# A change to a kernel

A Trainium2 kernel in raw Bass. Each change is traced through the code before it is run; then its result is given, and at the end why.

## The kernel

This version passes the check below. Parts that the changes do not touch are left out, as marked.

~~~python
import concourse.bass as bass
from concourse import mybir
import numpy as np
from collections import namedtuple
from contextlib import ExitStack, contextmanager
F32 = mybir.dt.float32
I32 = mybir.dt.int32
ALU = mybir.AluOpType
ACT = mybir.ActivationFunctionType
AX = mybir.AxisListType
MAX_OVER_PARTITIONS = bass.bass_isa.ReduceOp.max
P = 128
F = 128
H = 4
C = F // H
HID = 2 * F
ED = 32
R = 8
T = 8
STACK = P // 32
GE = T * P
RING = 8
HALF = 4
UNIT = 4
SLACK = 64
TABS = 4
INNER_AT = 2
APART = 6
WEIGHTS_FIRST = -7
LAST_APART = 4
NORMED_AT = 14
PAIRS = T // 2
SPAN = 24
KEYS = SPAN * R
# ... lines 35 to 37 left out
TAB = AS + 2 * H
# ... lines 39 to 41 left out
SLOPE = 0.2
SPREAD = 20.0
BIG = 3.0e38
# ... lines 45 to 50 stand in the diff
    nbatch += 1 - nbatch % 2
    nt = nbatch * nb
    ng = -(-e // (GE * HALF)) * HALF
    return Shapes(n, e, nt, nt * P, nt * P + P, ng, nb, nbatch, nb * P, units_of(n, e, nt, ng))
def units_of(n, e, nt, ng):
# ... lines 56 to 60 left out
    units, first, at = [], 0, -APART
    for u, m in enumerate(sizes):
        end = (first + m) * P
        after = ng - 1 if end >= n else min(ng - 1, -(-(end + SLACK) * e // (n * GE)) - 1)
        at = max(after, at + APART)
# ... lines 66 to 68 left out
def mlp_units(sh):
    units = list(sh.units)
    if len(units) > 1:
        units[-1] = units[-1]._replace(at=max(units[-1].after, units[-2].at + LAST_APART))
    placed, tab, late = [], 0, False
    for unit, one, two in zip(units, units[1:] + [None], units[2:] + [None] * 2):
        joined = one.at + 7 if one else 0
        late = late or two is None or joined + 3 > two.at + 2 or two.at + 2 >= sh.NG or joined <= unit.at + NORMED_AT
# ... lines 77 to 86 stand in the diff
    need = np.zeros(sh.NG, np.float32)
    for unit in sh.units:
        need[unit.after + 1:] = (unit.first + unit.tiles) * P
    return need
def wait(eng, sem, value):
    if isinstance(value, int) and value <= 0:
        return
    eng.wait_ge(sem, value)
# ... lines 95 to 98 left out
def sweep(eng, sh, stages):
    def at(n, parity):
        for fn, lag in stages:
# ... lines 102 to 110 left out
    if max(lag for _, lag in stages) == 1:
# ... lines 112 to 114 left out
        self.nc, self.ctx, self.sh, self.ins, self.out = nc, ctx, sh, ins, out
        self.phases = 0
        def sb(name, shape, dt=F32):
            return ctx.enter_context(nc.sbuf_tensor(name, shape, dt))
        self.x = sb("x_nodes", [P, sh.NT, F])
        self.acc = sb("acc_t", [P, 2, max(sh.NW, (RING_TILES * P + SPAN) * R // 2)])
        self.den = self.acc[0:1 + H, 1, :]
        self.ring = self.acc[:, :, :].rearrange("p a c -> p (a c)")
# ... lines 123 to 128 left out
        self.ident = sb("ident", [P, P])
# ... lines 130 to 134 left out
        self.rel_w = sb("rel_w", [P, R, F])
# ... lines 136 to 150 left out
def phase(net, names, *rings):
# ... lines 152 to 161 left out
    with ExitStack() as ctx:
        def sb(name, shape, dt=F32):
            return ctx.enter_context(nc.sbuf_tensor(name + tag, shape, dt))
        def ps(name, shape):
            return ctx.enter_context(nc.psum_tensor(name + tag, shape, F32))
        scope = namedtuple("Scope", ["sb", "ps", "block"] + list(sems))
        with nc.Block() as block:
            yield scope(sb, ps, block, **sems)
    nc.clear_and_free_semaphores(handles)
    nc.all_engine_barrier()
def tiled(ap, n, width):
    return ap.unsqueeze(2).broadcast_to([P, n, width])
def over_tiles(ap, n, width):
    return ap.unsqueeze(1).broadcast_to([P, n, width])
def quads(sh):
    return [slice(t, min(t + UNIT, sh.NT)) for t in range(0, sh.NT, UNIT)]
def first_tables(net):
    nc, sh, a = net.nc, net.sh, net.ins
# ... lines 180 to 183 left out
    with phase(net, names, ["x_in"], len(parts), ["stored"], TABS) as s:
        lw = s.sb("lin_w", [P, 3, F])
# ... lines 186 to 205 left out
        xt = s.sb("xt", [P, 2, UNIT, P])
        tab = s.sb("tab", [P, TABS, UNIT, TAB])
# ... lines 208 to 210 left out
        work = s.sb("work", [P, sh.NT, H])
        px = [s.ps(f"px{k}", [P, UNIT, P]) for k in range(2)]
# ... lines 213 to 218 left out
        def _(sp):
            with nc.allow_non_contiguous_dma(reason="small weights, once"):
# ... lines 221 to 230 left out
                ]:
                    sp.dma_start(to, of).then_inc(s.weights_in, 16)
# ... lines 233 to 239 left out
                ]:
                    sp.dma_start(to, of).then_inc(s.rest_in, 16)
            sp.wait_ge(s.zero_done, 1)
            sp.dma_start(net.adc_table[sh.NP:sh.NW, :], zeros[:, :]).then_inc(s.zero_stored, 16)
            for u, tiles in enumerate(parts):
                sp.wait_ge(s.tab_done, u + 1)
                sp.dma_start(table[:, tiles, :], tab[:, u % TABS, 0:tiles.stop - tiles.start, :]).then_inc(s.stored[u % TABS], 16)
# ... lines 247 to 250 left out
        def _(act):
            act.dma_start(net.ident[:, :], a["ident"]).then_inc(s.x_in[0], 16)
# ... lines 253 to 256 left out
            for u, tiles in enumerate(parts):
# ... lines 258 to 260 left out
                nc.scalar.copy(xt[:, u % 2, 0:m, :], px[u % 2][:, 0:m, :]).then_inc(s.xt_ready, 1)
        @s.block.tensor
        def _(pe):
            def turn(u):
                pe.wait_ge(s.x_in[u], 16 if u else 32)
                wait(pe, s.xt_ready, u - 1)
# ... lines 267 to 269 left out
            def multiply(u):
                pe.wait_ge(s.xt_ready, u + 1)
                wait(pe, s.evacuated, u - 1)
                for t in range(parts[u].stop - parts[u].start):
                    end = nc.tensor.matmul(ph[u % 2][:, t, 0:TAB], xt[:, u % 2, t, :], net.gat_w[0][:, :], start=True, stop=True)
                end.then_inc(s.product, 1)
# ... lines 276 to 298 left out
        def _(dve):
# ... lines 300 to 304 left out
            def evacuate(u):
# ... lines 306 to 309 left out
                nc.vector.tensor_tensor(tab[:, k, 0:m, :], ph[u % 2][:, 0:m, 0:TAB], over_tiles(net.gat_row[:, 0, :], m, TAB), ALU.add).then_inc(s.evacuated, 1)
# ... lines 311 to 407 left out
def segment_max(net, keep_self):
    nc, sh, a = net.nc, net.sh, net.ins
    names = ["started", "loaded", "gathered", "spread_over", "head_done", "c_done", "sp_passed",
             "pool_passed", "dve_passed"]
    with phase(net, names) as s:
# ... lines 413 to 419 left out
        work = s.sb("work", [P, sh.NT, H])
# ... lines 421 to 461 left out
        def _(dve):
            def body():
# ... lines 464 to 487 left out
                nc.vector.tensor_tensor(work[:, :, :], most[:, :, :], net.adc[:, :, 0:H], ALU.add)
                dve.drain()
                nc.vector.scalar_tensor_tensor(net.adc[:, :, H:2 * H], work[:, :, :], SLOPE, work[:, :, :], ALU.mult, ALU.max)
                dve.drain().then_inc(s.c_done, 1)
            where_wide(dve, body)
# ... lines 493 to 499 stand in the diff
            if begins(unit, lag) == step:
                fn(unit)
def steps_of(sh, stages, pieces):
    ends = [sh.NG + lag for _, lag in stages] + [begins(unit, lag) + 1 for _, lag in pieces for unit in sh.units]
    return range(max(ends + [0]))
def drive(sh, stages, pieces):
    for step in steps_of(sh, stages, pieces):
        for stage, lag in stages:
            if 0 <= step - lag < sh.NG:
                stage(step - lag)
        run_units(sh, step, pieces)
def weave(sh, parts):
    stages, pieces = ([(fn, lag) for fn, lag, unit in parts if unit == by_unit] for by_unit in (False, True))
    for step in steps_of(sh, stages, pieces):
        for fn, lag, by_unit in parts:
# ... lines 515 to 519 left out
    for unit in sh.units:
# ... lines 521 to 529 left out
def pick(eng, net, fast, slow, flag=None):
# ... lines 531 to 541 left out
def columns(unit):
    return slice(unit.first * P, (unit.first + unit.tiles) * P)
# ... lines 544 to 549 left out
def unit_moments(nc, six, buf, m):
    for t in range(m):
        nc.vector.bn_stats(six[:, t, :], buf[:, t, :])
def variances(nc, six, work, m):
    dve = nc.vector
    pairs = work[:, 0:2, :].rearrange("p a t -> p (a t)").rearrange("p (t a) -> p t a", a=2)
    square, var = work[:, 2, 0:m], work[:, 3, 0:m]
    for t in range(m):
        dve.bn_aggr(pairs[:, t, :], six[:, t, :])
    dve.drain()
    dve.tensor_scalar(var, pairs[:, 0:m, 1], EPS, None, ALU.add)
    dve.drain()
    dve.reciprocal(square, var)
def refine(nc, scale, shift, work, m):
    dve = nc.vector
    pairs = work[:, 0:2, :].rearrange("p a t -> p (a t)").rearrange("p (t a) -> p t a", a=2)
    square, var = work[:, 2, 0:m], work[:, 3, 0:m]
    dve.tensor_tensor(square, scale[:, 0:m], scale[:, 0:m], ALU.mult)
    dve.drain()
    dve.scalar_tensor_tensor(square, square, -0.5, var, ALU.mult, ALU.mult)
    dve.drain()
    dve.scalar_tensor_tensor(scale[:, 0:m], square, 1.5, scale[:, 0:m], ALU.add, ALU.mult)
    dve.drain()
    dve.scalar_tensor_tensor(shift[:, 0:m], pairs[:, 0:m, 0], -1.0, scale[:, 0:m], ALU.mult, ALU.mult)
def gat_pass(net, layer):
    nc, sh, a = net.nc, net.sh, net.ins
# ... lines 576 to 580 left out
    with phase(net, names, ["gathered"], RING, ["operands_in", "hot_stored"], HALF) as s:
# ... lines 582 to 585 left out
        hot = s.sb("hot", [P, HALF, T, P])
# ... lines 587 to 592 left out
        six = s.sb("six", [P, UNIT, 6])
        work = s.sb("work", [P, 4, UNIT])
        scale = s.sb("scale", [P, UNIT])
        shift = s.sb("shift", [P, UNIT])
# ... lines 597 to 603 left out
        else:
# ... lines 605 to 607 left out
            xt = s.sb("xt", [P, UNIT, P])
            tab = s.sb("tab", [P, 2, UNIT, HID])
            pair_base = s.sb("pair_base", [P, sh.NG, PAIRS], I32)
            caps = s.sb("caps", [1, sh.NG * PAIRS])
            lead = s.sb("lead", [P, sh.NG, PAIRS])
# ... lines 613 to 616 left out
        p_sum = s.ps("p_sum", [P, 512])
# ... lines 618 to 632 left out
        def _(sp):
            def load(n):
# ... lines 635 to 637 left out
                wait(sp, s.turned_onehot, n - HALF + 1)
                wait(sp, s.adc_gathered, n - HALF + 1)
                first = window(sp, net, n)
                sp.dma_start(drow[:, half, :], a["dst_rows"][n:n + 1, :].rearrange("g e -> (g e)").partition_broadcast(P)).then_inc(s.operands_in[half], 16)
                sp.dma_start(adw[:, half, :], net.adc_table[bass.ds(first, P), :]).then_inc(s.operands_in[half], 16)
            def store_hot(n):
                half = n % HALF
                sp.wait_ge(s.onehot, n + 1)
                sp.dma_start(net.hot_table[n:n + 1, :, :].rearrange("g p e -> p (g e)"), hot[:, half, :, :].rearrange("p t e -> p (t e)")).then_inc(s.hot_stored[half], 16)
            def store_table(unit):
                sp.wait_ge(s.tab_done, unit.u + 1)
                sp.dma_start(table[:, tiles_of(unit), :], tab[:, unit.u % 2, 0:unit.tiles, :]).then_inc(stored[unit.u % 2], 16)
# ... lines 650 to 652 left out
            def load_slow(g):
# ... lines 654 to 656 left out
                sp.wait_ge(s.added, (g + 1) * sh.NT)
                sp.sem_inc(s.sp_passed, 1)
            sp.dma_start(net.adc_table[0:sh.NP, :].rearrange("(t p) c -> p t c", p=P), net.adc[:, :, :]).then_inc(s.adc_stored, 16)
            pieces = [(store_out if last else store_table, 9 + HALF)]
# ... lines 661 to 668 left out
            def fast():
                drive(sh, [(load, 0)] + ([] if last else [(store_hot, HALF - 1)]), pieces)
                if not last:
                    for k in range(HALF):
                        wait(sp, s.hot_stored[k], 16 * len(range(k, sh.NG, HALF)))
# ... lines 674 to 678 left out
            for k in range(2):
                wait(sp, stored[k], 16 * len(sh.units[k::2]))
# ... lines 681 to 703 left out
        def _(dve):
# ... lines 705 to 734 left out
            def weigh(n):
                dve.wait_ge(s.weights_ready, n + 1)
                hr = rows[:, n % RING, :, 0:F].rearrange("p t (h c) -> p t h c", c=C)
                wt = p_weight[:, n % 2, :, :].unsqueeze(3).broadcast_to([P, T, H, C])
                nc.vector.tensor_tensor(hr, hr, wt, ALU.mult).then_inc(s.messages, 1)
            def add(n):
                first = window(dve, net, n)
                dve.wait_ge(s.sums_turned, n + 1)
                part, dpart = net.acc[:, 0, bass.ds(first, P)], net.den[:, bass.ds(first, P)]
# ... lines 744 to 746 left out
            def divide(unit):
                m, tiles = unit.tiles, tiles_of(unit)
                dve.wait_ge(s.node_sums, unit.u + 1)
                if last:
                    own = by_head(net.h_self[:, tiles, :])
# ... lines 752 to 776 left out
            def factors(unit):
# ... lines 778 to 780 left out
            def residual(unit):
                m, tiles = unit.tiles, tiles_of(unit)
                dve.wait_ge(s.inner_normed, unit.u + 1)
                nc.vector.tensor_tensor(o[:, 0:m, :], o[:, 0:m, :], over_tiles(p_vec[:, 1, :], m, F), ALU.mult)
                dve.drain()
                nc.vector.tensor_tensor(o[:, 0:m, :], o[:, 0:m, :], over_tiles(p_vec[:, 2, :], m, F), ALU.add)
                dve.drain()
                nc.vector.scalar_tensor_tensor(net.x[:, tiles, :], o[:, 0:m, :], 0.0, net.x[:, tiles, :], ALU.max, ALU.add)
                dve.drain()
                unit_moments(nc, six, net.x[:, tiles, :], m)
                dve.drain()
                variances(nc, six, work, m)
                dve.drain().then_inc(s.variance, 1)
# ... lines 794 to 797 left out
            def evacuate(unit):
# ... lines 799 to 810 left out
            def slow_window(v, k):
# ... lines 812 to 828 left out
                part, dpart = net.acc[:, 0, bass.ds(k * P, P)], net.den[:, bass.ds(k * P, P)]
# ... lines 830 to 877 left out
            pieces = [(divide, 4), (factors, 5)]
# ... lines 879 to 886 left out
        def _(act):
# ... lines 888 to 894 left out
            def copy_sums(n):
                act.wait_ge(s.summed, n + 1)
                wait(act, s.sums_turned, n - 1)
                nc.scalar.copy(sums[:, n % 2, :], p_sum[:, 0:SUMS]).then_inc(s.sums_copied, 1)
            def root(unit):
                act.wait_ge(s.variance, (2 if last else 1) * unit.u + 1)
                nc.scalar.activation(scale[:, 0:unit.tiles], work[:, 2, 0:unit.tiles], ACT.Sqrt).then_inc(s.rooted, 1)
            def inner_normalise(unit):
                act.wait_ge(s.factors, 2 * unit.u + 1)
# ... lines 904 to 906 left out
            def outer_root(unit):
                act.wait_ge(s.variance, 2 * unit.u + 2)
                nc.scalar.activation(scale[:, 0:unit.tiles], work[:, 2, 0:unit.tiles], ACT.Sqrt).then_inc(s.rooted, 1)
            def normalise(unit):
                act.wait_ge(s.factors, 2 * unit.u + 2 if last else unit.u + 1)
# ... lines 912 to 915 left out
            def copy_x(unit):
                act.wait_ge(s.x_turned, unit.u + 1)
                nc.scalar.copy(xt[:, 0:unit.tiles, :], pa[:, 0:unit.tiles, :]).then_inc(s.xt_ready, 1)
            def slow_window(v, k):
# ... lines 920 to 925 left out
                nc.scalar.copy(sums[:, 0, :], p_sum[:, 0:SUMS]).then_inc(s.sums_copied, 1)
            if last:
                act.wait_ge(s.self_logits, 1)
                nc.scalar.activation(e[:, :, :], e[:, :, :], ACT.Exp).then_inc(s.self_weights, 1)
                pieces = [(root, 4), (inner_normalise, 5), (outer_root, 6), (normalise, 7)]
            else:
                pieces = [(root, 4), (normalise, 5), (copy_x, 6)]
# ... lines 933 to 939 left out
        def _(pe):
            def spread_adc(n):
                k, half = n % 2, n % HALF
                pe.wait_ge(s.turned_onehot, n + 1)
                pe.wait_ge(s.operands_in[half], (n // HALF + 1) * 32)
# ... lines 945 to 954 left out
            def turn(n):
# ... lines 956 to 958 left out
                nc.tensor.transpose(p_turn[0:1 + H, P:2 * P], sums[:, n % 2, ONE:SUMS], net.ident[:, :]).then_inc(s.sums_turned, 1)
            def turn_sums(unit, fast):
                pe.wait_ge(s.added, all_added(unit, fast))
                wait(pe, s.normed if last else s.tab_done, unit.u)
                for t in range(unit.tiles):
                    cols = slice((unit.first + t) * P, (unit.first + t + 1) * P)
# ... lines 965 to 967 left out
            def turn_x(unit):
                pe.wait_ge(s.normed, unit.u + 1)
                for t in range(unit.tiles):
                    end = nc.tensor.transpose(pa[:, t, :], net.x[:, unit.first + t, :], net.ident[:, :])
                end.then_inc(s.x_turned, 1)
            def multiply(unit):
                pe.wait_ge(s.xt_ready, unit.u + 1)
                for t in range(unit.tiles):
                    end = nc.tensor.matmul(ph[t // 2][:, t % 2, :], xt[:, t, :], w1x[:, :], start=True, stop=True)
                end.then_inc(s.node_product, 1)
            def slow_window(v, k):
# ... lines 979 to 988 left out
                nc.tensor.transpose(p_turn[0:1 + H, P:2 * P], sums[:, 0, ONE:SUMS], net.ident[:, :]).then_inc(s.sums_turned, 1)
            def pieces(fast):
# ... lines 991 to 997 left out
            if not last:
                pe.wait_ge(s.w_done, 1)
                pe.wait_ge(s.far_ready, 1)
                nc.tensor.matmul(p_node[0][0:1, 0:P], far[:, 0:1], net.ident[:, :], start=True, stop=True).then_inc(s.far_row, 1)
            pe.wait_ge(s.always, 1)
            pick(pe, net, fast, slow)
# ... lines 1004 to 1010 stand in the diff
    with phase(net, names, ["gathered"], RING) as s:
        idx = s.sb("idx", [P, T], I32)
        dsts = s.sb("dsts", [P, T], I32)
# ... lines 1014 to 1016 left out
        hot = s.sb("hot", [P, HALF, T, KEYS])
        types_i = s.sb("types_i", [P, sh.NG, T], I32)
        types = s.sb("types", [P, sh.NG, T])
        key = s.sb("key", [P, sh.NG, T])
        pair_base = s.sb("pair_base", [P, sh.NG, PAIRS], I32)
        lead = s.sb("lead", [P, sh.NG, PAIRS])
        ring_row = s.sb("ring_row", [1, 3, sh.NG * PAIRS])
        ring_i = s.sb("ring_i", [1, sh.NG * PAIRS], I32)
        keys = s.sb("keys", [P, KEYS])
        mask = s.sb("mask", [P, T, R])
        gate = s.sb("gate", [P, 2, T])
        lw = s.sb("lw", [P, F])
        six = s.sb("six", [P, UNIT, 6])
        work = s.sb("work", [P, 4, UNIT])
# ... lines 1031 to 1036 stand in the diff
        most_all = s.sb("most_all", [P, 2 * H])
        spread_all = s.sb("spread_all", [1, H + 1])
        bounds = s.sb("bounds", [P, sh.NT, H])
        p_sum = [s.ps(f"p_sum{k}", [P, 2, 2 * P]) for k in range(2)]
        p_keys = s.ps("p_keys", [P, KEYS])
# ... lines 1042 to 1051 stand in the diff
                sp.dma_start(idx[:, :], a["src_cols"][bass.ds(g, 1), :, :].rearrange("g p t -> p (g t)")).then_inc(s.index_in, 16)
                sp.dma_start(dsts[:, :], a["dst_cols"][bass.ds(g, 1), :, :].rearrange("g p t -> p (g t)")).then_inc(s.index_in, 16)
                sp.dma_start(kinds_i[:, :], a["type_all"][:, bass.ds(g, 1), :].rearrange("p g t -> p (g t)")).then_inc(s.index_in, 16)
                sp.wait_ge(s.added, (g + 1) * sh.NT)
                sp.sem_inc(s.sp_passed, 1)
            def store(unit):
                sp.wait_ge(s.tab_done, unit.u + 1)
                sp.dma_start(table[:, tiles_of(unit), :], tab[:, unit.u % 2, 0:unit.tiles, :]).then_inc(stored[unit.u % 2], 16)
# ... lines 1060 to 1062 left out
            sp.dma_start(lw[:, :], a["L2_gnn_loop_weight"]).then_inc(s.weights_in, 16)
# ... lines 1064 to 1069 left out
            for k in range(2):
                wait(sp, stored[k], 16 * len(sh.units[k::2]))
        @s.block.gpsimd
        def _(pool):
# ... lines 1074 to 1080 left out
            def gather_slow(g):
                pool.wait_ge(s.index_in, (g + 1) * 48)
                pool.sem_inc(s.pool_passed, 1)
                for t in range(T):
                    pool.indirect_dma_start(
                        out=rows[:, 0, t, :], out_offset=None, in_=net.gated_table[:, :],
                        in_offset=bass.IndirectOffsetOnAxis(ap=idx[:, t:t + 1], axis=0),
# ... lines 1088 to 1093 stand in the diff
            pool.wait_ge(s.bound, 1)
            nc.gpsimd.partition_all_reduce(most_all[:, :], most[:, :], P, MAX_OVER_PARTITIONS).then_inc(s.bound_all, 1)
        @s.block.vector
        def _(dve):
            def gated(kinds, slot):
                nc.vector.tensor_tensor(mask[:, :, :], tiled(kinds, T, R), over_tiles(p_keys[:, 0:R], T, R), ALU.is_equal)
                dve.drain()
                nc.vector.tensor_tensor(mask[:, :, :], mask[:, :, :], rows[:, slot, :, F:GATED], ALU.mult)
# ... lines 1102 to 1113 stand in the diff
                    if w % 2 == 0:
                        dve.wait_ge(s.summed, 2 * n + w // 2 + 1)
                    part = net.ring[:, bass.ds(at[w], KEYS)]
                    nc.vector.tensor_tensor(part, part, p_sum[w // 2][:, w % 2, 0:KEYS], ALU.add)
# ... lines 1118 to 1120 left out
            def close(unit):
                for t in range(unit.first, unit.first + unit.tiles):
                    if t and t % RING_TILES == 0:
                        nc.vector.tensor_tensor(net.ring[:, 0:KEYS], net.ring[:, 0:KEYS], net.ring[:, MARGIN:MARGIN + KEYS], ALU.add)
                        dve.drain()
                        nc.vector.memset(net.ring[:, MARGIN:MARGIN + KEYS], 0.0)
                dve.drain().then_inc(s.closed, 1)
# ... lines 1128 to 1144 stand in the diff
                dve.drain().then_inc(s.factors, 1)
            def evacuate(unit):
                m, k = unit.tiles, unit.u % 2
                dve.wait_ge(s.tab_product, unit.u + 1)
                wait(dve, stored[unit.u % 2], 16 * (unit.u // 2))
                wait(dve, s.kept, unit.u - 1)
                for t in range(0, m, 2):
                    some = slice(t, min(t + 2, m))
                    nc.vector.tensor_tensor(tab[:, k, some, :], ph[t // 2][:, 0:some.stop - t, 0:TAB], over_tiles(net.gat_row[:, 1, :], some.stop - t, TAB), ALU.add)
# ... lines 1154 to 1162 left out
            def slow_window(v, k):
# ... lines 1164 to 1166 left out
                for r in range(R):
                    if r:
                        dve.wait_ge(s.summed, v * R + r)
                    nc.vector.tensor_tensor(rows[:, 1, :, 0:F], rows[:, 0, :, 0:F], mask[:, :, r:r + 1].broadcast_to([P, T, F]), ALU.mult)
                    dve.drain().then_inc(s.weighed, 1)
                    dve.wait_ge(s.summed, v * R + r + 1)
# ... lines 1173 to 1175 left out
                part = net.acc[:, 0, bass.ds(k * P, P)]
                nc.vector.tensor_tensor(part, part, pu[:, 0, :], ALU.add)
                dve.drain().then_inc(s.added, 1)
            def prepare():
# ... lines 1180 to 1183 left out
                base, part, at = (ring_row[:, k, :] for k in range(3))
# ... lines 1185 to 1191 left out
                nc.vector.scalar_tensor_tensor(flat, flat, float(R), types[:, :, :].rearrange("p g t -> p (g t)"), ALU.mult, ALU.add)
                for lap in range(RING_TILES, sh.NT, RING_TILES):
                    nc.vector.tensor_scalar(part, base, float(lap * P), -float(MARGIN), ALU.is_ge, ALU.mult)
                    dve.drain()
                    nc.vector.tensor_tensor(at, at, part, ALU.add)
                    dve.drain()
# ... lines 1198 to 1204 stand in the diff
            def slow():
                slow_visits(dve, sh, slow_group, slow_window)
                drive_units(sh, pieces(False))
# ... lines 1208 to 1222 left out
            nc.vector.scalar_tensor_tensor(net.adc[:, :, H:2 * H], bounds[:, :, :], SLOPE, bounds[:, :, :], ALU.mult, ALU.max)
            dve.drain()
        @s.block.scalar
# ... lines 1226 to 1233 stand in the diff
            def normalise(unit):
                act.wait_ge(s.factors, unit.u + 1)
                for t in range(unit.tiles):
                    tile = net.x[:, unit.first + t, :]
                    end = nc.scalar.activation(tile, tile, ACT.Identity, scale=scale[:, t:t + 1], bias=shift[:, t:t + 1])
                end.then_inc(s.normed, 1)
# ... lines 1240 to 1266 stand in the diff
                    for t in range(half * T // 2, (half + 1) * T // 2):
                        w, lead_in = divmod(t, T // PAIRS)
                        end = nc.tensor.matmul(p_sum[half][:, w % 2, 0:KEYS], rows[:, n % RING, t, 0:F], hot[:, n % HALF, t, :],
# ... lines 1270 to 1303 stand in the diff
                wait(pe, s.tab_done, unit.u)
                for t in range(unit.tiles):
                    end = nc.tensor.matmul(ph[t // 2][:, t % 2, 0:TAB], new_xt[:, t, :], net.gat_w[1][:, :], start=True, stop=True)
                end.then_inc(s.tab_product, 1)
            def slow_window(v, k):
                for r in range(R):
                    pe.wait_ge(s.weighed, v * R + r + 1)
                    for t in range(T):
                        end = nc.tensor.matmul(p_sum[0][:, 0, 0:P], rows[:, 1, t, 0:F], hot[:, 0, t, 0:P], start=(t == 0), stop=(t == T - 1))
                    end.then_inc(s.summed, 1)
                    pe.wait_ge(s.copied, v * R + r + 1)
# ... lines 1315 to 1321 stand in the diff
                slow_visits(pe, sh, None, slow_window)
                drive_units(sh, pieces(False))
            pe.wait_ge(s.always, 1)
            pick(pe, net, fast, slow, net.near)
def mlp_pass(net):
    nc, a = net.nc, net.ins
    sh = net.sh._replace(units=mlp_units(net.sh))
# ... lines 1329 to 1333 left out
    with phase(net, names, ["gathered"], RING, ["operands_in", "hot_in"], HALF, ["stored"], 2) as s:
# ... lines 1335 to 1338 left out
        hot = s.sb("hot", [P, HALF, T, P])
# ... lines 1340 to 1350 left out
        xt = s.sb("xt", [P, UNIT, P])
        o = s.sb("o", [P, UNIT, F])
        gamma, beta = (o[:, 2 * k:2 * k + 2, :].rearrange("p t f -> p (t f)") for k in range(2))
        six = s.sb("six", [P, UNIT, 6])
        work = s.sb("work", [P, 2, 4, UNIT])
        scales = s.sb("scale", [P, 2, UNIT])
        shifts = s.sb("shift", [P, 2, UNIT])
# ... lines 1358 to 1364 left out
        p_sum = [s.ps(f"p_sum{k}", [P, UNIT, P]) for k in range(2)]
        p_affine = s.ps("p_affine", [P, 2, HID])
        pu = s.ps("pu", [P, UNIT, P])
# ... lines 1368 to 1373 left out
        xt_last = eat[:, 0:2, :, :].rearrange("p a b f -> p (a b) f")
# ... lines 1375 to 1377 left out
        def pu_of(unit):
            return p_last if is_last(unit) else pu
        def xt_of(unit):
            return xt_last if is_last(unit) else xt
# ... lines 1382 to 1393 left out
        def _(sp):
            def load(n):
                half = n % HALF
                wait(sp, s.edge_product, 2 * (n - HALF + 1))
                sp.dma_start(eat[:, half, :, :], a["edge_t"][n:n + 1, :, :, :].rearrange("g k h e -> k (g h) e")).then_inc(s.operands_in[half], 16)
            def load_hot(n):
                half = n % HALF
                wait(sp, s.summed, n - HALF + 1)
                sp.dma_start(hot[:, half, :, :].rearrange("p t e -> p (t e)"), net.hot_table[n:n + 1, :, :].rearrange("g p e -> p (g e)")).then_inc(s.hot_in[half], 16)
            def load_slow(g):
# ... lines 1404 to 1406 left out
                sp.wait_ge(s.added, (g + 1) * sh.NT)
# ... lines 1408 to 1413 left out
            def load_unit_weights(unit):
                if unit.u:
                    return
                for to, of in [(w2[:, :, :], a["L1_gnn_W2"].rearrange("(k p) o -> p k o", p=P)),
# ... lines 1418 to 1422 left out
                    sp.dma_start(to, of).then_inc(s.unit_in, 16)
                for to, of in [(net.rel_w[:, :, :], a["L2_gnn_W"].rearrange("r i o -> i r o")),
# ... lines 1425 to 1427 left out
                    sp.dma_start(to, of).then_inc(s.rel_in, 16)
# ... lines 1429 to 1431 left out
            pieces = [(load_unit_weights, WEIGHTS_FIRST), (store_table, OfTable(3 + HALF))]
# ... lines 1433 to 1438 left out
            for k in range(2):
                wait(sp, s.stored[k], 16 * len(sh.units[k::2]))
        @s.block.gpsimd
        def _(pool):
# ... lines 1443 to 1463 left out
            wait(pool, s.node_product, len(sh.units) - 1)
# ... lines 1465 to 1467 left out
            pool.wait_ge(s.node_product, len(sh.units))
            nc.gpsimd.memset(net.acc[:, :, tail:], 0.0)
        @s.block.vector
        def _(dve):
            def add_product(slot, done):
                for half in range(2):
                    dve.wait_ge(s.edge_product, done + half + 1)
                    tt = slice(half * T // 2, (half + 1) * T // 2)
                    nc.vector.tensor_tensor(rows[:, slot, tt, :], rows[:, slot, tt, :], p_pre[half][:, :, :], ALU.add).then_inc(s.pre, 1)
            def affine(slot):
# ... lines 1478 to 1482 left out
                nc.vector.tensor_tensor(rows[:, slot, :, :], rows[:, slot, :, :], over_tiles(p_affine[:, 1, :], T, HID), ALU.add).then_inc(s.scaled, 1)
# ... lines 1484 to 1486 left out
            def scale(n):
                dve.wait_ge(s.deviation, n + 1)
                affine(n % RING)
            def add(n):
                first = window(dve, net, n)
                dve.wait_ge(s.summed, n + 1)
                part = net.acc[:, :, bass.ds(first, P)]
# ... lines 1494 to 1501 left out
            def slow_window(v, k):
# ... lines 1503 to 1507 left out
                part = net.acc[:, :, bass.ds(k * P, P)]
# ... lines 1509 to 1536 left out
            def join(unit):
                m, k, to, of = unit.tiles, unit.u % 2, o_of(unit), pu_of(unit)
# ... lines 1539 to 1550 left out
            def node_affine(unit):
                m, to = unit.tiles, o_of(unit)
# ... lines 1553 to 1557 left out
            def residual(unit):
                m, k, tiles = unit.tiles, unit.u % 2, tiles_of(unit)
                dve.wait_ge(s.activated, unit.u + 1)
                nc.vector.scalar_tensor_tensor(net.x[:, tiles, :], net.x[:, tiles, :], 2.0, o_of(unit)[:, 0:m, :], ALU.mult, ALU.add)
                dve.drain()
                unit_moments(nc, six, net.x[:, tiles, :], m)
                dve.drain()
                variances(nc, six, work[:, k, :, :], m)
                dve.drain().then_inc(s.rejoined, 1)
# ... lines 1567 to 1598 left out
        def _(act):
# ... lines 1600 to 1619 left out
            def copy_x(unit):
# ... lines 1621 to 1625 left out
            def inner_normalise(unit):
                k, to = unit.u % 2, o_of(unit)
# ... lines 1628 to 1646 left out
            def copy_new(unit, fast):
# ... lines 1648 to 1665 left out
        def _(pe):
# ... lines 1667 to 1705 left out
            def turn_x(unit, fast):
                if unit.u == 0:
                    pe.wait_ge(s.w2u_ready, 1)
                    pe.wait_ge(s.rel_ready, 1)
                if is_last(unit):
                    pe.wait_ge(s.scaled, sh.NG)
                else:
                    wait(pe, s.joined, unit.u)
                    wait(pe, s.gate_read, early_up_to(unit.u - 2 if fast else unit.u - 1))
                for t in range(unit.tiles):
                    end = nc.tensor.transpose(pu_of(unit)[:, t, :], net.x[:, unit.first + t, :], net.ident[:, :])
                end.then_inc(s.x_turned, 1)
            def multiply(unit, fast, part):
                if part == 0:
                    pe.wait_ge(s.added, unit.after + 1 if fast else sh.NG * sh.NT)
                    pe.wait_ge(s.xt_ready, unit.u + 1)
                split = min(2, unit.tiles)
                to, of = pu_of(unit), xt_of(unit)
                for t in (range(split), range(split, unit.tiles))[part]:
                    cols = slice((unit.first + t) * P, (unit.first + t + 1) * P)
                    nc.tensor.matmul(to[:, t, :], of[:, t, :], wu[:, 0, :], start=True, stop=False)
                    nc.tensor.matmul(to[:, t, :], net.acc[:, 0, cols], w2u[:, 0, :], start=False, stop=False)
                    nc.tensor.matmul(to[:, t, :], net.acc[:, 1, cols], w2u[:, 1, :], start=False, stop=False)
                    end = nc.tensor.matmul(to[:, t, :], net.ones_row[:, :], bu[:, :], start=False, stop=True)
                    if t == unit.tiles - 1:
                        end.then_inc(s.node_product, 1)
            def turn_new(unit, fast):
                pe.wait_ge(s.lifted, unit.u + 1)
                if unit.late:
                    pe.wait_ge(s.pre, 2 * sh.NG)
                    wait(pe, s.gate_read, unit.u - 1)
                else:
                    pe.wait_ge(s.joined, unit.u + 2 if fast else unit.u + 1)
                for i in range(unit.tiles):
                    end = nc.tensor.transpose(p_new(unit)[:, i, :], stage[:, unit.u % 2, i, 0:F], net.ident[:, :])
                end.then_inc(s.new_turned, 1)
# ... lines 1742 to 1747 left out
            def pieces(fast):
# ... lines 1749 to 1770 left out
def build(nc, sh, ins, out, only=None):
    with ExitStack() as ctx:
        net = Net(nc, ctx, sh, ins, out)
        net.only = only
        first_tables(net)
        segment_max(net, keep_self=False)
        gat_pass(net, 0)
        mlp_pass(net)
        net.h_self = ctx.enter_context(nc.sbuf_tensor("h_self", [P, sh.NT, F], F32))
        rel_pass(net)
        segment_max(net, keep_self=True)
# ... lines 1782 to 1817 left out
    sh = shapes_of(inputs["x"].shape[0], inputs["src"].shape[0])
# ... lines 1819 to 1832 left out
~~~

## The check

Each version is built for the chip and then run in the instruction-level simulator with its race detector on. The run must end, and the outputs must be finite and agree with the reference within bounds. A version can fail by a data race, a semaphore race, a deadlock, NaN or inf, wrong values, a read of memory that it has not written, or a refusal by the build. The simulator fills memory that was never written with NaN and refuses most reads of bytes that still belong to an earlier tile.

## Change 1, to the kernel above

~~~diff
--- before.py
+++ after.py
@@ -45,6 +45,7 @@
 Shapes = namedtuple("Shapes", "N E NT NP NW NG NB NBATCH BN units")
 Unit = namedtuple("Unit", "u first tiles after at tab late")
 OfTable = namedtuple("OfTable", "lag")
+OfTiles = namedtuple("OfTiles", "lag")
 def shapes_of(n, e):
     nb = 7
     nbatch = n // (P * nb) + 1
@@ -77,10 +78,15 @@
         tab = max(sh.NG + 2, unit.at + NORMED_AT + 1, tab + 3) if late else joined
         placed.append(unit._replace(tab=tab, late=late))
     return tuple(placed)
+def rel_units(sh):
+    units = list(sh.units)
+    if len(units) > 1:
+        units[-1] = units[-1]._replace(at=max(units[-1].after, units[-2].at + 3))
+    return tuple(units)
 def highest_bases(sh):
     cap = np.zeros((sh.NG, PAIRS), np.float32)
     for n in range(sh.NG):
-        cleared = sum(unit.tiles for unit in sh.units if unit.at + 4 <= n)
+        cleared = sum(unit.tiles for unit in sh.units[:-2] if unit.at + unit.tiles + 3 <= n)
         cap[n, :] = (RING_TILES + cleared) * P - SPAN
     return cap.reshape(-1)
 def least_bases(sh):
@@ -493,7 +499,11 @@
 def lags_of(first, count):
     return [first + i for i in range(count)]
 def begins(unit, lag):
-    return unit.tab + lag.lag if isinstance(lag, OfTable) else unit.at + lag
+    if isinstance(lag, OfTable):
+        return unit.tab + lag.lag
+    if isinstance(lag, OfTiles):
+        return unit.at + unit.tiles + lag.lag
+    return unit.at + lag
 def run_units(sh, step, pieces):
     for fn, lag in pieces:
         for unit in sh.units:
@@ -1004,7 +1014,8 @@
 def ring_at(t):
     return (t % RING_TILES) * P
 def rel_pass(net):
-    nc, sh, a = net.nc, net.sh, net.ins
+    nc, a = net.nc, net.ins
+    sh = net.sh._replace(units=rel_units(net.sh))
     names = ["always", "weights_in", "onehot", "weighed", "summed", "copied", "spread", "added", "closed", "index_in", "pool_passed", "sp_passed", "dve_passed", "act_passed", "pe_passed",
              "x_turned", "xt_ready", "node_product", "variance", "rooted", "factors", "normed", "new_turned", "new_ready", "tab_product",
              "tab_done", "kept", "stored0", "stored1", "bound", "bound_all"]
@@ -1031,6 +1042,7 @@
         scale = s.sb("scale", [P, UNIT])
         shift = s.sb("shift", [P, UNIT])
         xt = s.sb("xt", [P, UNIT, P])
+        xt_last = s.sb("xt_last", [P, 2, P])
         new_xt = s.sb("new_xt", [P, UNIT, P])
         tab = s.sb("tab", [P, 2, UNIT, TAB])
         most = s.sb("most", [P, 2 * H])
@@ -1042,10 +1054,20 @@
         px = s.ps("px", [P, UNIT, P])
         pu = s.ps("pu", [P, UNIT, P])
         ph = [s.ps(f"ph{k}", [P, 2, 2 * P]) for k in range(2)]
+        px_last = s.ps("px_last", [P, UNIT, P])
+        pu_last = p_sum[0][:, :, :].rearrange("p b (a f) -> p (b a) f", f=F)
         table = net.gat_table.rearrange("(t p) c -> p t c", p=P)
         stored = [s.stored0, s.stored1]
         by_relation = net.ring.rearrange("p (n r) -> p n r", r=R)
         MARGIN = RING_TILES * P * R
+        def own(unit):
+            return unit.u and unit.u == len(sh.units) - 1 and unit.tiles <= 2
+        def px_of(unit):
+            return px_last if own(unit) else px
+        def pu_of(unit):
+            return pu_last if own(unit) else pu
+        def xt_of(unit):
+            return xt_last if own(unit) else xt
         @s.block.sync
         def _(sp):
             def load_slow(g):
@@ -1088,6 +1110,10 @@
                     ).then_inc(s.gathered[0], 16)
             def fast():
                 drive(sh, [(gather, 0)], [])
+                for unit in sh.units[-2:]:
+                    pool.wait_ge(s.node_product, unit.u + 1)
+                    for t in range(unit.first, unit.first + unit.tiles):
+                        nc.gpsimd.memset(net.ring[:, ring_at(t) * R:(ring_at(t) + P) * R], 0.0)
             def slow():
                 slow_visits(pool, sh, gather_slow, None)
             pick(pool, net, fast, slow, net.near)
@@ -1102,12 +1128,13 @@
                 dve.drain()
             def one_hot(n):
                 dve.wait_ge(s.gathered[n % RING], landed(sh, n))
-                wait(dve, s.weighed, n - 1)
                 gated(types[:, n, :], n % RING)
                 nc.vector.tensor_reduce(gate[:, n % 2, :], mask[:, :, :], AX.X, ALU.add)
                 dve.drain()
                 wait(dve, s.summed, 2 * (n - HALF + 1))
-                nc.vector.tensor_tensor(hot[:, n % HALF, :, :], tiled(key[:, n, :], T, KEYS), over_tiles(p_keys[:, :], T, KEYS), ALU.is_equal).then_inc(s.onehot, 1)
+                for t in range(T):
+                    end = nc.vector.tensor_scalar(hot[:, n % HALF, t, :], p_keys[:, :], key[:, n, t:t + 1], gate[:, n % 2, t:t + 1], ALU.is_equal, ALU.mult)
+                end.then_inc(s.onehot, 1)
             def add(n):
                 at = [dve.value_load(ring_i[0:1, v:v + 1], min_val=0, max_val=MARGIN - R) for v in range(n * PAIRS, (n + 1) * PAIRS)]
                 for w in range(PAIRS):
@@ -1128,17 +1155,19 @@
             def residual(unit, fast):
                 m, tiles = unit.tiles, tiles_of(unit)
                 dve.wait_ge(s.node_product, unit.u + 1)
-                nc.vector.scalar_tensor_tensor(net.x[:, tiles, :], pu[:, 0:m, :], 0.0, net.x[:, tiles, :], ALU.max, ALU.add)
-                if fast:
-                    for t in range(unit.first, unit.first + m):
-                        nc.vector.memset(net.ring[:, ring_at(t) * R:(ring_at(t) + P) * R], 0.0)
-                else:
+                nc.vector.scalar_tensor_tensor(net.x[:, tiles, :], pu_of(unit)[:, 0:m, :], 0.0, net.x[:, tiles, :], ALU.max, ALU.add)
+                if not fast:
                     nc.vector.memset(net.acc[:, 0, columns(unit)], 0.0)
                 dve.drain()
                 unit_moments(nc, six, net.x[:, tiles, :], m)
                 dve.drain()
                 variances(nc, six, work, m)
                 dve.drain().then_inc(s.variance, 1)
+            def clear(unit):
+                if unit.u < len(sh.units) - 2:
+                    for t in range(unit.first, unit.first + unit.tiles):
+                        nc.vector.memset(net.ring[:, ring_at(t) * R:(ring_at(t) + P) * R], 0.0)
+                    dve.drain()
             def factors(unit):
                 dve.wait_ge(s.rooted, unit.u + 1)
                 refine(nc, scale, shift, work, unit.tiles)
@@ -1198,7 +1227,7 @@
                 nc.vector.tensor_copy(ring_i[:, :], at)
                 dve.drain().then_inc(s.always, 1)
             def pieces(fast):
-                return ([(close, 3)] if fast else []) + [(lambda unit: residual(unit, fast), 4), (factors, 5), (evacuate, 8)]
+                return ([(close, 2)] if fast else []) + [(lambda unit: residual(unit, fast), OfTiles(2)), (factors, OfTiles(3))] + ([(clear, OfTiles(3))] if fast else []) + [(evacuate, OfTiles(6))]
             prepare()
             def fast():
                 drive(sh, [(one_hot, 0), (add, 2)], pieces(True))
@@ -1226,8 +1255,9 @@
         def _(act):
             def copy_x(unit):
                 act.wait_ge(s.x_turned, unit.u + 1)
-                wait(act, s.node_product, unit.u)
-                nc.scalar.copy(xt[:, 0:unit.tiles, :], px[:, 0:unit.tiles, :]).then_inc(s.xt_ready, 1)
+                if not own(unit):
+                    wait(act, s.node_product, unit.u)
+                nc.scalar.copy(xt_of(unit)[:, 0:unit.tiles, :], px_of(unit)[:, 0:unit.tiles, :]).then_inc(s.xt_ready, 1)
             def root(unit):
                 act.wait_ge(s.variance, unit.u + 1)
                 nc.scalar.activation(scale[:, 0:unit.tiles], work[:, 2, 0:unit.tiles], ACT.Sqrt).then_inc(s.rooted, 1)
@@ -1240,27 +1270,21 @@
             def copy_new(unit):
                 act.wait_ge(s.new_turned, unit.u + 1)
                 wait(act, s.tab_product, unit.u)
-                nc.scalar.copy(new_xt[:, 0:unit.tiles, :], px[:, 0:unit.tiles, :]).then_inc(s.new_ready, 1)
+                nc.scalar.copy(new_xt[:, 0:unit.tiles, :], px_of(unit)[:, 0:unit.tiles, :]).then_inc(s.new_ready, 1)
             def keep(unit):
                 act.wait_ge(s.tab_done, unit.u + 1)
                 nc.scalar.copy(net.h_self[:, tiles_of(unit), :], tab[:, unit.u % 2, 0:unit.tiles, 0:F]).then_inc(s.kept, 1)
-            def weigh(n):
-                act.wait_ge(s.onehot, n + 1)
-                for t in range(T):
-                    slot = hot[:, n % HALF, t, :]
-                    end = nc.scalar.activation(slot, slot, ACT.Copy, scale=gate[:, n % 2, t:t + 1])
-                end.then_inc(s.weighed, 1)
-            pieces = [(copy_x, 2), (root, 4), (normalise, 5), (copy_new, 6), (keep, 8)]
+            pieces = [(copy_x, 1), (root, OfTiles(2)), (normalise, OfTiles(3)), (copy_new, OfTiles(4)), (keep, OfTiles(6))]
             act.wait_ge(s.always, 1)
             def fast():
-                drive(sh, [(weigh, 0)], pieces)
+                drive(sh, [], pieces)
             def slow():
                 drive_units(sh, pieces)
             pick(act, net, fast, slow, net.near)
         @s.block.tensor
         def _(pe):
             def add_up(n):
-                pe.wait_ge(s.weighed, n + 1)
+                pe.wait_ge(s.onehot, n + 1)
                 for half in range(2):
                     if n:
                         pe.wait_ge(s.added, 2 * (n - 1) + half + 1)
@@ -1270,34 +1294,37 @@
                                                start=(lead_in == 0), stop=(lead_in == T // PAIRS - 1))
                     end.then_inc(s.summed, 1)
             def turn_x(unit):
-                wait(pe, s.new_ready, unit.u)
+                if not own(unit):
+                    wait(pe, s.new_ready, unit.u)
                 for t in range(unit.tiles):
-                    end = nc.tensor.transpose(px[:, t, :], net.x[:, unit.first + t, :], net.ident[:, :])
+                    end = nc.tensor.transpose(px_of(unit)[:, t, :], net.x[:, unit.first + t, :], net.ident[:, :])
                 end.then_inc(s.x_turned, 1)
-            def multiply(unit, fast, part):
-                if part == 0:
+            def multiply(unit, t, fast):
+                if t >= unit.tiles:
+                    return
+                if t == 0:
                     if fast:
                         pe.wait_ge(s.closed, unit.u + 1)
                     else:
                         pe.wait_ge(s.added, sh.NG * sh.NT)
                     pe.wait_ge(s.xt_ready, unit.u + 1)
-                    wait(pe, s.variance, unit.u)
-                split = min(2, unit.tiles)
-                for t in (range(split), range(split, unit.tiles))[part]:
-                    nc.tensor.matmul(pu[:, t, :], xt[:, t, :], lw[:, :], start=True, stop=False)
-                    if fast:
-                        first = ring_at(unit.first + t)
-                        for r in range(R):
-                            end = nc.tensor.matmul(pu[:, t, :], by_relation[:, first:first + P, r], net.rel_w[:, r, :], start=False, stop=(r == R - 1))
-                    else:
-                        cols = slice((unit.first + t) * P, (unit.first + t + 1) * P)
-                        end = nc.tensor.matmul(pu[:, t, :], net.acc[:, 0, cols], net.ident[:, :], start=False, stop=True)
-                    if t == unit.tiles - 1:
-                        end.then_inc(s.node_product, 1)
+                    if not own(unit):
+                        wait(pe, s.variance, unit.u)
+                to = pu_of(unit)[:, t, :]
+                nc.tensor.matmul(to, xt_of(unit)[:, t, :], lw[:, :], start=True, stop=False)
+                if fast:
+                    first = ring_at(unit.first + t)
+                    for r in range(R):
+                        end = nc.tensor.matmul(to, by_relation[:, first:first + P, r], net.rel_w[:, r, :], start=False, stop=(r == R - 1))
+                else:
+                    cols = slice((unit.first + t) * P, (unit.first + t + 1) * P)
+                    end = nc.tensor.matmul(to, net.acc[:, 0, cols], net.ident[:, :], start=False, stop=True)
+                if t == unit.tiles - 1:
+                    end.then_inc(s.node_product, 1)
             def turn_new(unit):
                 pe.wait_ge(s.normed, unit.u + 1)
                 for t in range(unit.tiles):
-                    end = nc.tensor.transpose(px[:, t, :], net.x[:, unit.first + t, :], net.ident[:, :])
+                    end = nc.tensor.transpose(px_of(unit)[:, t, :], net.x[:, unit.first + t, :], net.ident[:, :])
                 end.then_inc(s.new_turned, 1)
             def tables(unit):
                 pe.wait_ge(s.new_ready, unit.u + 1)
@@ -1315,7 +1342,7 @@
                     end = nc.tensor.matmul(pu[:, 0, :], net.rel_w[:, r, :], new_xt[:, r % 2, :], start=(r == 0), stop=(r == R - 1))
                 end.then_inc(s.spread, 1)
             def pieces(fast):
-                return [(turn_x, 2), (lambda unit: multiply(unit, fast, 0), 3), (lambda unit: multiply(unit, fast, 1), 3), (turn_new, 6), (tables, 7)]
+                return [(turn_x, 1)] + [(lambda unit, t=t: multiply(unit, t, fast), 2 + t) for t in range(UNIT)] + [(turn_new, OfTiles(4)), (tables, OfTiles(5))]
             def fast():
                 drive(sh, [(add_up, 0)], pieces(True))
             def slow():
~~~

### Trace

1. Hunks in order.
- `OfTiles`, `begins`: a lag counted from `unit.at + unit.tiles`.
- `rel_units`: moves the last unit to `max(after, units[-2].at + 3)`, in `rel_pass` only.
- `highest_bases`: counts only `units[:-2]`, at `at + tiles + 3`.
- New SBUF `xt_last` [P,2,P]; new PSUM `px_last`; `pu_last` aliases `p_sum[0]`; `own`, `px_of`, `pu_of`, `xt_of` select them.
- Pool clears the ring of the last two units after `node_product`.
- `one_hot` becomes T `tensor_scalar` instructions with `gate` folded in; ACT `weigh` goes; PE waits `onehot`.
- DVE: ring clearing leaves `residual` for `clear`; `close` is at lag 2, `residual` at tiles+2, `factors` at tiles+3, `evacuate` at tiles+6.
- ACT: `copy_x` 1, `root` tiles+2, `normalise` tiles+3, `copy_new` tiles+4.
- PE: `turn_x` 1, one `multiply` per tile at 2+t, `turn_new` tiles+4, `tables` tiles+5.

2. PSUM space. `p_sum` takes 2 banks, `p_keys` 1 (192 fp32), `px` 1, `pu` 1, `ph` 2 and `px_last` 1 (4*128 fp32 = 2 KiB). The printed sum is 8 of 8 banks. `xt_last` adds 1 KiB per partition of SBUF. The SBUF total cannot be formed from the printed lines.

3. `one_hot`. Inputs are `p_keys` (PSUM, one tensor) and two [P,1] fp32 scalars, `key` and `gate`; the output is SBUF fp32. VectorE may take one tensor from PSUM, so the operands are legal. `gate` is followed by `dve.drain()` before it is read as a scalar. The removed `wait(dve, s.weighed, n - 1)` protected `gate` from ACT, which no longer reads it. Overwriting `hot[n % HALF]` still follows `wait(dve, s.summed, 2 * (n - HALF + 1))`. PE's `onehot` wait is met by the last of the eight instructions on a strict FIFO engine. This closes.

4. Is `close` at lag 2 too early? `add` has lag 2 and stages precede pieces in `drive`, so at step `after + 2` `add(after)` is issued before `close`, and `at >= after`. `close` ends in a drain that increments `closed`. This holds.

5. Does `pu_last` collide with `p_sum[0]`? The last unit has `after = ng-1`, so its `close` follows `add(ng-1)`, which read `p_sum`. PE waits `closed >= u+1` before writing. Groups t=0 and t=1 in that bank follow each other, so the second `start=True` clears bits only after the first group ended. No collision on the fast path.

6. Pool clearing. Pool waits `node_product >= u+1`, whose matmuls read the ring after `closed`. `highest_bases` no longer counts those two units as cleared, so no later window is allowed into their slots through the caps. DVE's `close` for the last unit writes slot 0 only if that unit owns slot 0, and the margin lies beyond `MARGIN`. `clear` for the other units is at tiles+3, and `add(n)` for the first n that counts it runs at step n+2, later on the same queue. No conflict found, provided units are counted in order.

7. PE order between ordinary units. `turn_x(u)` waits `new_ready >= u`, which needs `turn_new(u-1)`. The first is at `at_u + 1`, the second at `at_{u-1} + tiles + 4`, and `turn_x` is listed first. For 4 tiles the gap must be at least 8, while `APART` guarantees only 6. At 16 edges per node, 512 nodes are 8 groups of 1024 edges, so the gap is 8 and `turn_x` at +9 follows `turn_new` at +8. The unit sizes (lines 56 to 60) and N, E are left out, so a hang here is possible but not shown.

8. The last two units, spacing 3. Take p with 4 tiles at A and l with 2 tiles at A+3, which is the case `own` serves. PE: `multiply(p, 0..3)` at A+2..A+5, `turn_x(l)` A+4, `multiply(l, 0)` A+5, `multiply(l, 1)` A+6. `node_product` is counted by p at A+5, then by l at A+6: the right order. For a one-tile l, t=0 stands earlier in the list than t=3 of p at step A+5, and the counts would swap. For two tiles this is sound.

9. DVE for the same pair. `residual(p)` is at A+4+2 = A+6 and `factors(p)` at A+4+3 = A+7. `residual(l)` is at A+3+2+2 = A+7. Which runs first at A+7? `pieces` lists `residual` before `factors`, and `run_units` loops over pieces outside and units inside. So DVE runs `residual(p)`, `residual(l)`, `factors(p)`, `factors(l)`.

10. What do they share? `six` and `work` are single: `work = s.sb("work", [P, 4, UNIT])`. `residual(l)` calls `variances(nc, six, work, m)`, which writes `pairs` (rows 0 and 1), `var` (`work[:, 3, 0:m]`) and `square` (`work[:, 2, 0:m]`). ACT's `root(p)` reads `work[:, 2, 0:unit.tiles]` after `variance >= p+1` and answers with `rooted`. The only DVE wait on `rooted` is in `factors`, which now comes after `residual(l)`.

11. Could another wait order them? `residual(l)` waits `node_product >= l+1`. PE's `multiply(l)` waits `closed` and `xt_ready`; as `own` it skips `wait(pe, s.variance, unit.u)`. `copy_x(l)` on ACT is at A+4, ahead of `root(p)` at A+6, so `xt_ready` says nothing of `root(p)`. Nothing orders ACT's read of row 2 before DVE's reciprocal into it.

12. The values fail too. `refine` for p reads `var` and `pairs` from `work`, whose first two columns then hold l's moments. Before the change the units kept `APART` = 6 with `residual` at +4 and `factors` at +5, so the overlap could not arise.

13. When is this avoided? `residual(l)` falls after `factors(p)` if the gap plus l's tiles exceeds p's tiles plus 1. With 4 and 2 tiles a gap of 4 would do. `max` chooses 3 unless `units[-1].after` lies further on. `rel_units` serves the case where the last unit's `after` is close behind, so a gap of 3 is likely.

14. Weighing. Ring clearing, aliasing and the new `one_hot` hold. The fault in steps 9 to 12 occurs on every schedule when a 4-tile unit is followed by a 2-tile unit at spacing 3: DVE overwrites `work` while ACT's square root may still read it. It rests on unprinted unit sizes. The hang of step 7 is the rival under other sizes. The forecast is a data race on `work` between `residual` of the last unit and `root` of the one before it.

Verdict before the run: it fails with a data race (chance of passing: 35 in 100).

### Result

The version deadlocked.

~~~text
DeadlockException: Deadlock detected!
simulate(): machine quiescent with 16 timeline(s) still parked — deadlock:
  Core 0: PE waits for ACT, ACT waits for PE.
  The program has branches, so an instruction said to be still to come may never run.
  Core 0: PE is stuck at I-44407 (Matmult, kernel.py:1300): new_ready_5 (Sem123) is 10 and must be >= 11. ACT I-42464 (TensorCopy, kernel.py:1273) would add 1, but comes 7 instructions after I-42455, where ACT is stuck; 15 more instructions would add to it.
  Core 0: ACT is stuck at I-42455 (EventSemapho
~~~

## Trying a fix

Step 7 found this hang. PE waits in `turn_x` of unit 11 for `new_ready` 11, which `copy_new` of unit 10 would give; ACT, its line cut, likely waits in `copy_x` of unit 11 for `x_turned`. Likely spacing 6 after four tiles, where `turn_new` needs 8.

~~~diff
--- before.py
+++ after.py
@@ -81,11 +81,15 @@
 def rel_units(sh):
     units = list(sh.units)
-    if len(units) > 1:
-        units[-1] = units[-1]._replace(at=max(units[-1].after, units[-2].at + 3))
+    for i in range(1, len(units)):
+        before, unit = units[i - 1], units[i]
+        gap = before.tiles + 4
+        if i == len(units) - 1 and unit.tiles <= 2:
+            gap = max(3, before.tiles - unit.tiles + 2)
+        units[i] = unit._replace(at=max(unit.after, before.at + gap))
     return tuple(units)
 def highest_bases(sh):
     cap = np.zeros((sh.NG, PAIRS), np.float32)
     for n in range(sh.NG):
-        cleared = sum(unit.tiles for unit in sh.units[:-2] if unit.at + unit.tiles + 3 <= n)
+        cleared = sum(unit.tiles for unit in rel_units(sh)[:-2] if unit.at + unit.tiles + 3 <= n)
         cap[n, :] = (RING_TILES + cleared) * P - SPAN
     return cap.reshape(-1)
~~~

With a gap of `tiles + 4`, `turn_new` and `copy_new` of one unit are issued before `turn_x` and `copy_x` of the next. The last small unit keeps its own buffers and gets a gap that also puts its `residual` after the previous `factors`. `highest_bases` uses the same places. No memory is added. The hang hid everything after unit 10, so the Pool clearing and the alias of `p_sum[0]` remain untested; a later fault is possible. Chance of passing: 80 in 100.

The patched version failed with a data race.

~~~text
RaceCondition: Single-core race (core 0)
WRITE(scale_5) without proper synchronization with prior op READ(scale_5) which is Activation instruction #1750, but this WRITE is only synchronized with Activation instructions through #1749.
Prior Instruction I-42472 : ACT Activation wait:S[factors_5]>=12 out=[dt.float32@x_nodes_set+5632:[[6272, 128], [1, 128]]] in=[dt.float32@x_nodes_set+5632:[[6272, 128], [1, 128]], dt.float32@shift_5_set:[[4, 128], [1, 1]], dt.float32@scale_5_set:[[4, 128], [1, 1]], 0] func=ActivationFunctionType.Identity 
Current Instruction I-42476 : ACT Activation wait:S[variance_5]>=13 out=[dt.float32@scale_5_set:[[4, 128], [1, 2]]] in=[dt.float32@work_5_set+8:[[16, 128], [1, 2]], 0, 1, 0] func=ActivationFunctionType.Sqrt  update:S[rooted_5]++1
~~~

### A second try, on top of the first

The first fault is gone: unit 11 passes `turn_x`, and a race it hid now shows. The prior read of `scale` is a `normalise` activation of unit 11 (`factors` 12), the write is `root` of unit 12 (`variance` 13, two tiles). Formerly `copy_new` of the earlier unit, waiting `new_turned`, stood between them. With three tiles and a gap of 3, both `root` of unit 12 and `copy_new` of unit 11 fall seven steps after unit 11, and `root` is listed first. Its `variance` follows `factors` of unit 11, not the end of `normalise`. ACT's program order does not suffice, so `root` must wait for `normed` of the earlier unit. The same loss of order touches `node_product`: an own unit skips `variance`, so its increment is tied to neither `residual`'s wait nor the counted increment.

~~~diff
--- before.py
+++ after.py
@@ -1264,4 +1264,5 @@
                 nc.scalar.copy(xt_of(unit)[:, 0:unit.tiles, :], px_of(unit)[:, 0:unit.tiles, :]).then_inc(s.xt_ready, 1)
             def root(unit):
+                wait(act, s.normed, unit.u)
                 act.wait_ge(s.variance, unit.u + 1)
                 nc.scalar.activation(scale[:, 0:unit.tiles], work[:, 2, 0:unit.tiles], ACT.Sqrt).then_inc(s.rooted, 1)
@@ -1313,5 +1314,7 @@
                         pe.wait_ge(s.added, sh.NG * sh.NT)
                     pe.wait_ge(s.xt_ready, unit.u + 1)
-                    if not own(unit):
+                    if own(unit):
+                        wait(pe, s.node_product, unit.u)
+                    else:
                         wait(pe, s.variance, unit.u)
                 to = pu_of(unit)[:, t, :]
~~~

`normalise` of unit 11 is issued before `root` of unit 12, so the new wait is always met. The PE wait names products issued earlier on PE, so it cannot hang. Neither needs memory. What remains is the tail that has not run yet: the last evacuation, the second `segment_max` and what comes after it. Chance of passing: 80 in 100.

The patched version passed the check.

The run confirms both cures, though not on a chip. Units now keep at least `before.tiles + 4` steps, so part of the permitted overlap is given up, while the small last unit keeps a gap that can still be 3. `highest_bases` follows those places. The `normed` wait is needed; no run tested the `node_product` wait alone, and it may add more order than needed. By the TensorE page of the Trainium skill, matmuls complete in program order, so on a chip the own unit's increment already comes after the counted one, contrary to the second try's last reason. The spacing of 6 in the first try was a guess at left-out lines.

## Why change 1 failed

An order of issue must hold at the least spacing that the schedule grants. `APART = 6` allows gaps of 6 and 7; after four tiles both leave `turn_x`, at gap + 1 and listed first, ahead of the `turn_new` it depends on. ACT's queue likely closes the same ring with `copy_x` ahead of `copy_new`. Before the change the lags 2 and 6 gave 8 after 6. A chip would hang too: the Trainium skill's TensorE page gives matmuls in program order and ScalarE as strict FIFO.

The second rule: a buffer that a compute instruction has read and a later compute instruction of the same engine writes needs, between the two, a drain or a wait that follows the end of that read. `scale` had one through `new_turned`, which stood ahead of the next `root` as long as `copy_new` came first.

The trace in hindsight. Step 7 held the first cause and let it go. It derived that "the gap must be at least 8, while `APART` guarantees only 6", then brought in "16 edges per node", which nothing printed supports, and called the hang "possible but not shown". Such a cycle has no timing in it: on the fast path a gap of 6 or 7 after four tiles always hangs, unless the next unit is an `own` one, which skips the `new_ready` wait. The ranking then put a fault of the last pair above one that an earlier pair can meet first.

Steps 9 to 12 follow from the lags for 4 and 2 tiles at spacing 3, but those sizes are not the ones that ran. The race message gives 49 tiles in `x_nodes`, puts unit 11 at tile 44 and gives unit 12 two tiles, so unit 11 has three. By the formula of step 13 a gap of 3 is then enough for `work`. No step compared `root` of the last unit with `normalise` of the one before, which share the single `scale`; that was the second fault. The patched version keeps `work` and `scale` single, widens the last gap where the tiles ask for it, and adds the missing wait.

To carry over. When a change moves the lags of pipelined pieces, compare every backward wait between neighbouring units with the least spacing the schedule guarantees, and with list order at equal steps. A wait whose producer depends on a later instruction of the same in-order queue never ends. Then check each single buffer for an order that only a displaced piece had supplied.
